# A change to a kernel

A Trainium2 kernel in raw Bass. Each change is traced through the code before it is run; then its result is given, and at the end why.

## The inputs

From the reference program:

~~~python
kernel_name = 'mk_gnn_preln_d1_gnn_r32_3cd6ac'
~~~

The reference program's inputs, by name, type and shape:

~~~text
x: float32 [50000, 512]
src: int32 [25000]
dst: int32 [25000]
edge_attr_20: float32 [25000, 20]
edge_attr_3: float32 [25000, 3]
edge_weight: float32 [25000]
L0_gnn_W_in2f_s: float32 [128, 128]
L0_gnn_W_in2f_v: float32 [128, 128]
L0_gnn_Wf1: float32 [20, 128]
L0_gnn_bf1: float32 [128]
L0_gnn_Wf2: float32 [128, 768]
L0_gnn_bf2: float32 [768]
L0_gnn_W1_s: float32 [256, 128]
L0_gnn_W1_v: float32 [256, 128]
L0_gnn_W2_s: float32 [128, 128]
L0_gnn_W2_v: float32 [128, 128]
~~~

## The kernel

This version passes the check below. Parts that the changes do not touch are left out, as marked.

~~~python
import math
from contextlib import ExitStack
import concourse.bass as bass
from concourse import mybir
F32 = mybir.dt.float32
I32 = mybir.dt.int32
BF16 = mybir.dt.bfloat16
ALU = mybir.AluOpType
ACT = mybir.ActivationFunctionType
P = 128
N_NODES = 50000
N_EDGES = 25000
D = 512
C = 128
N_RBF = 20
EPS = 1e-5
LOG2 = math.log(2.0)
Y0 = 1.0 / math.sqrt(4.0 * math.pi)
Y1_SCALE = math.sqrt(3.0 / (4.0 * math.pi))
RANK_TILES = -(-N_EDGES // P)
CHUNK = 7
N_CHUNKS = RANK_TILES // CHUNK
UNROLL = 4
UNITS = (4, 3)
LAG = 4
DIGIT = 256
HIGHS = N_NODES // DIGIT + 1
ACT_HIGHS = (1, 3, 5)
HIGH_SLOTS = 3
PAD_KEY = HIGHS * DIGIT - 1
ATTR = 4 + N_RBF
REC = 32
W_NODE, W_SOURCE, W_WEIGHT, W_VEC, W_RBF = 0, 1, 2, 3, 6
GROUP = 4
REAL = P - 1
N_GROUPS = -(-N_EDGES // (GROUP * REAL))
SORTED = RANK_TILES * P
PAD_ROWS = 11
N_ROWS = 1 + SORTED + PAD_ROWS * P
SKIP = 65536.0
SLOTS = 4
assert RANK_TILES % CHUNK == 0 and N_CHUNKS % UNROLL == 0 and N_GROUPS % SLOTS == 2
assert N_ROWS > GROUP * REAL * (N_GROUPS + 2) + 1
COPY_CHUNKS = 100
COPY_FIRST = 22
COPY_PER_CHUNK = 3
def at_least(eng, sem, value):
    if not (isinstance(value, int) and value <= 0):
        eng.wait_ge(sem, value)
def wait_apart(eng, sem, value, passed):
    eng.wait_ge(sem, value)
    eng.sem_inc(passed, 1)
def gnn_kernel(nc, x, src_cols, src_rows, dst_cols, attrs, w_in_s, w_in_v, wf1, bf1, wf2, bf2,
               w1_s, w1_v, w2_s, w2_v, out):
    table = nc.dram_tensor("records_by_node", [N_ROWS, REC], F32, kind="Internal").ap()
    ctx = ExitStack()
    with ctx:
        def sb(name, shape, dt=F32):
            return ctx.enter_context(nc.sbuf_tensor(name, shape, dt))
        def sem(name):
            return ctx.enter_context(nc.semaphore(name))
        ident = sb("ident", [P, P])
        ones_m = sb("ones_m", [P, P])
        after = sb("after", [P, P])
        before = sb("before", [P, UNITS[0] * P])
# ... lines 66 to 73 left out
        def part(room, start, *dims, dt=F32):
            per = 2 if dt == BF16 else 1
            flat = room[:, start:start + math.prod(dims) // per]
            if dt != F32:
                flat = flat.bitcast(dt)
            if len(dims) == 1:
                return flat
            names = "abcd"[:len(dims)]
            return flat.rearrange(f"p ({' '.join(names)}) -> p {' '.join(names)}", **dict(zip(names, dims)))
        TILE_KEYS = CHUNK * P
# ... lines 84 to 111 left out
        w_t = sb("w_t", [P, 2, C])
        wf1_sb = sb("wf1_sb", [N_RBF, C])
        bf1_sb = sb("bf1_sb", [P, 1])
        bf2_sb = sb("bf2_sb", [P, 4])
# ... lines 116 to 133 left out
        gsum = sb("gsum", [P, 2, 3, GROUP, C])
        sel = sb("sel", [P, 2, GROUP, P])
        ft_sb = sb("ft_sb", [N_RBF, GROUP * P])
        fa = sb("fa", [P, 3, GROUP * P])
        fr = sb("fr", [P, GROUP * P])
# ... lines 139 to 147 left out
        psum = [ctx.enter_context(nc.psum_tensor(f"bank{i}", [P, 512], F32)) for i in range(8)]
        FB = psum[0:4]
        b_sq, b_z, b_seg, b_s = psum[4:8]
        counts_ps, off_ps, look_ps = psum[0], psum[1], psum[2:6]
        S = {}
        for n in """keys_in iotas consts digits_made dig_made onehots_free onehots_made counts_upper counts_split
# ... lines 154 to 157 left out
                    stats_made mv_made mean_made var_made h_made g_first g_part pre_made
                    keyb_ready ft_ready h1_ready t_ready j_ready w_ready sq_ready z_ready seg_ready st_ready s2_ready
                    ft_copied h1_read f_exp f_ln t_copied w_copied sq_copied s_copied st_read b_exp b_ln
                    sel_made sel_done sp_done prod_done y_made v_added ssp_done s_added zeroed pool_passed dve_passed carried carry_start f_abs b_abs ys_made hirow_made""".split():
            S[n] = sem(n)
        chunk_keys = [sem(f"chunk_keys{h}") for h in range(2)]
# ... lines 164 to 169 left out
        SORT_LOOPS = N_CHUNKS // UNROLL
        N_LOOPS = N_GROUPS // SLOTS
        def steps(eng, step, first):
            for s in range(first, SLOTS):
                step(s, s // SLOTS, s % SLOTS)
            with eng.Fori(1, N_LOOPS) as i:
                for k in range(SLOTS):
                    step(SLOTS * i + k, i, k)
            for s in range(SLOTS * N_LOOPS, N_GROUPS):
                step(s, N_LOOPS, s % SLOTS)
        def loads(i, k, ahead, per):
            return per * 16 * (i + (k + ahead) // SLOTS + 1)
        block = ctx.enter_context(nc.Block())
        @block.sync
        def _(sp):
# ... lines 185 to 189 left out
            sp.dma_start(wf2_raw[:], wf2[:, 0:4 * C]).then_inc(S["weights_in"], 16)
            sp.dma_start(wf1_sb[:], wf1).then_inc(S["weights_in"], 16)
            sp.dma_start(bf1_sb[:], bf1.rearrange("(c a) -> c a", a=1)).then_inc(S["weights_in"], 16)
            for v in range(2):
# ... lines 194 to 198 left out
            def load_keys(c, h):
                sp.dma_start(keyrow[:, h, :], rows[:, bass.ds(c * TILE_KEYS, TILE_KEYS)].to_broadcast([P, TILE_KEYS])).then_inc(chunk_keys[h], 16)
            def load_recs(c, hh):
                sp.dma_start(recs[:, hh, :, 2:2 + ATTR], attr[:, bass.ds(c * CHUNK, CHUNK), :]).then_inc(chunk_recs[hh], 16)
# ... lines 203 to 209 left out
            def copy(c):
                sp.dma_start(o5[bass.ds(c * per, per), :], x5[bass.ds(c * per, per), :]).then_inc(S["copied"], 16)
            for c in range(COPY_FIRST):
                copy(c)
            def next_chunk(c, i, hh):
                sp.wait_ge(S["same_made"], (c - 1) * CHUNK + 2)
                load_keys(c, hh % 2)
                if not isinstance(i, int):
                    sp.wait_ge(chunk_out[hh], i * (16 * CHUNK))
                    load_recs(c, hh)
                for n in range(COPY_PER_CHUNK):
                    copy(c * COPY_PER_CHUNK + (COPY_FIRST + n - 2 * COPY_PER_CHUNK))
# ... lines 222 to 234 left out
            def load_rec(g, slot):
                src = bass.AP(table.tensor, g * (GROUP * REAL * REC), [[REC, P], [REAL * REC, GROUP], [1, REC + 1]])
                sp.dma_start(rec[:, slot, :, :], src).then_inc(rec_in[slot], 16)
            for g in range(SLOTS):
                load_rec(g, g)
            with sp.Fori(0, N_LOOPS) as i:
                for k in range(SLOTS):
                    s = SLOTS * i + k
                    sp.wait_ge(S["sel_done"], s + 1)
                    sp.wait_ge(S["ft_ready"], s + 1)
                    sp.wait_ge(S["scale_made"], 2 * s + 2)
# ... lines 246 to 251 left out
        def _(g):
            pool = nc.gpsimd
            pool.iota(iota_f[:], [[1, DIGIT]], base=0, channel_multiplier=0, allow_small_or_imprecise_dtypes=True).then_inc(S["iotas"], 1)
            pool.iota(iota_p[:], [[P, 2]], base=0, channel_multiplier=1, allow_small_or_imprecise_dtypes=True).then_inc(S["iotas"], 1)
            pool.memset(ones_m[:], 1.0).then_inc(S["consts"], 1)
            pool.memset(recs[:], 0.0).then_inc(S["consts"], 1)
# ... lines 258 to 279 left out
            def rows(b, slot):
                g.wait_ge(S["s_added"], b + 1)
                g.wait_ge(S["copied"], 16 * COPY_CHUNKS)
                g.sem_inc(S["pool_passed"], 1)
                for j in range(GROUP):
                    pool.indirect_dma_start(out, bass.IndirectOffsetOnAxis(ap=scat_i[:, slot, j:j + 1], axis=0),
                                            xs[:, slot, j, :], None, bounds_check=last_node, oob_is_err=False).then_inc(rows_out[slot], 16)
            def step(s, i, k):
                q = (k + 3) % SLOTS
                n = s + 3
                if n < N_GROUPS + 1 if isinstance(n, int) else True:
                    g.wait_ge(rec_in[q], loads(i, k, 3, 1))
                    at_least(g, S["t_ready"], 5 * s)
# ... lines 293 to 329 left out
                if not isinstance(p, int) or p < N_GROUPS:
# ... lines 331 to 344 left out
                    if not isinstance(p, int) or p >= 0:
                        z = (k + 2) % SLOTS
                        at_least(g, S["sel_done"], s + 1)
                        pool.tensor_tensor(scale[:, k % 2, :], newt[:, 3, 0:4], rec[:, z, :, W_WEIGHT], ALU.mult).then_inc(S["scale_made"], 1)
                        wait_apart(g, S["scale_made"], 2 * p + 1, S["pool_passed"])
# ... lines 350 to 355 left out
        def _(a):
# ... lines 357 to 361 left out
            def highs(tiles, slots, hh, n, free=None):
                for m, (j, slot) in enumerate(zip(tiles, slots)):
                    a.wait_ge(S["high_made"], n + m + 1)
                    act(high_far[:, slot, :], iota_b[:, 0:HIGHS], ACT.Abs, bias=dig[:, hh, 3, j:j + 1]).then_inc(S["high_far_made"], 1)
                for m, (j, slot) in enumerate(zip(tiles, slots)):
                    if free is not None:
                        a.wait_ge(S["onehots_free"], free + j + 1)
                    a.wait_ge(S["high_far_made"], n + m + 1)
                    act(onehot[:, j, 0, 0:HIGHS], high_far[:, slot, :], ACT.Relu, scale=-1.0, bias=1.0).then_inc(S["high_made"], 1)
# ... lines 371 to 380 left out
                    (m_a, wraw[:, 2, :], mix * Y0), (m_b, wraw[:, 3, :], mix * Y1_SCALE / math.sqrt(3.0)),
                    (w2_sb, wraw[:, 6, :], root))):
                act(dst[:], src, ACT.Copy, scale=factor).then_inc(S["weights_made"], 1)
            for v in range(2):
                for b in range(2):
                    cols = wf2_raw[:, 2 * C * v:2 * C * (v + 1)].rearrange("p (c a) -> p a c", a=2)[:, b, :]
                    act(wf2_sb[:, 2 * v + b, :], cols, ACT.Copy).then_inc(S["weights_made"], 1)
            a.wait_ge(S["weights_u"], 1)
            act(u_c[:], b_z[:, 0:C], ACT.Copy, scale=mix * root * Y1_SCALE).then_inc(S["weights_made"], 1)
            act(u_d[:], b_z[:, C:2 * C], ACT.Copy, scale=mix * root * Y0).then_inc(S["weights_made"], 1)
            def upper_counts(c, e):
                a.wait_ge(S["counts_moved"], 2 * c + e + 1)
                a.wait_ge(S["looked_up"], c * CHUNK + (UNITS[0] - UNITS[1] if e == 0 else UNITS[0]))
                act(counts_sb[:, e, 0, :, :], counts_ps[:].rearrange("p (a b) -> p a b", a=2), ACT.Copy).then_inc(S["counts_upper"], 1)
            def chunks(i, first=False):
                for hh in range(UNROLL):
                    c = UNROLL * i + hh
                    h = hh % 2
                    n = N_CHUNKS * len(ACT_HIGHS) + c * CHUNK
                    a.wait_ge(S["dig_made"], N_CHUNKS + c + 1)
                    if not (first and hh == 0):
                        a.wait_ge(S["counts_moved"], 2 * c)
                    highs((0, 1), (0, 1), hh, n)
                    upper_counts(c, 0)
                    highs((2, 3), (2, 3), hh, n + 2)
                    a.wait_ge(S["hirow_made"], c + 1)
                    at_least(a, S["high_t_made"], c)
                    act(high_far_t[:], hirow, ACT.Abs, bias=minus_p[:]).then_inc(S["high_t_far"], 1)
                    if not (first and hh == 0):
                        a.wait_ge(S["counts_moved"], 2 * c + 1)
                    highs((4, 5), (0, 1), hh, n + 4)
                    a.wait_ge(S["high_t_far"], c + 1)
                    act(onehot_t[:, h, 0, :], high_far_t[:], ACT.Relu, scale=-1.0, bias=1.0).then_inc(S["high_t_made"], 1)
                    upper_counts(c, 1)
                    highs((6,), (2,), hh, n + 6)
            chunks(0, first=True)
            with a.Fori(1, SORT_LOOPS) as i:
                chunks(i)
            def t_copy(f, i):
                a.wait_ge(S["t_ready"], 5 * f + i + 1)
                at_least(a, S["j_ready"], 5 * f)
                act(h_t[:, i, :], FB[(3 + i) % 4][:], ACT.Copy).then_inc(S["t_copied"], 1)
            def w_copy(f, i):
                bank, bias = ((0, 0), (1, 2), (3, 1), (1, 3))[i]
                a.wait_ge(S["w_ready"], 4 * f + i + 1)
                at_least(a, S["prod_done"], 6 * f)
                act(w_sb[:, i, :], FB[bank][:], ACT.Identity, bias=bf2_sb[:, bias:bias + 1]).then_inc(S["w_copied"], 1)
            def sq_copy(b, k, j):
                a.wait_ge(S["sq_ready"], 4 * b + j + 1)
                act(y[:, k % 2, j, 0:C], b_sq[:, 0:C], ACT.Copy).then_inc(S["ys_made"], 1)
                act(zq[:, j % 2, :], b_sq[:, C:2 * C], ACT.Copy).then_inc(S["sq_copied"], 1)
            def s_copy(b, j):
                a.wait_ge(S["seg_ready"], 4 * b + j + 1)
                at_least(a, S["st_ready"], b)
                act(s_sb[:, j, :], b_seg[:, 0:C], ACT.Copy).then_inc(S["s_copied"], 1)
            def carry(t, par, j):
                a.wait_ge(S["v_added"], t + 1)
                a.wait_ge(S["y_made"], t + 2)
                a.wait_ge(S["ys_made"], t + 2)
                act(y[0:1, par, j, :], b_seg[0:1, :], ACT.Copy).then_inc(S["carried"], 1)
            def normalise(p, z, tiles):
                a.wait_ge(S["mean_made"], p + 1)
                for j in tiles:
                    act(xg[:, z, j, :], xg[:, z, j, :], ACT.Relu, bias=minus_mean[:, j:j + 1]).then_inc(S["h_made"], 1)
            def step(s, i, k):
                b, f, n = s, s + 1, s + 3
                prep, early = (not isinstance(s, int) or 0 <= s + 2 < N_GROUPS), (not isinstance(s, int) or s + 3 < N_GROUPS)
                z = (k + 2) % SLOTS
                known = isinstance(s, int)
                back, front, pre = (not known or s >= 0), (not known or 0 <= s + 1 < N_GROUPS), (not known or s + 2 < N_GROUPS)
                if front:
                    a.wait_ge(S["ft_ready"], f + 1)
                    at_least(a, S["h1_ready"], f)
                    act(ft_sb[:], FB[1][0:N_RBF, :], ACT.Copy).then_inc(S["ft_copied"], 1)
                if back:
                    sq_copy(b, k, 0)
                if prep:
                    normalise(s + 2, z, (2,))
                if back:
                    carry(4 * b - 1, k % 2, 0)
                if front:
                    a.wait_ge(S["h1_ready"], f + 1)
                    at_least(a, S["f_exp"], f)
                    act(fa[:, 0, :], FB[2][:], ACT.Abs, bias=bf1_sb[:]).then_inc(S["f_abs"], 1)
                if back:
                    sq_copy(b, k, 1)
                if front:
                    at_least(a, S["sp_done"], f)
                    act(fr[:], FB[2][:], ACT.Relu, bias=bf1_sb[:]).then_inc(S["h1_read"], 1)
                    a.wait_ge(S["f_abs"], f + 1)
                    at_least(a, S["f_ln"], f)
                    act(fa[:, 1, :], fa[:, 0, :], ACT.Exp, scale=-1.0).then_inc(S["f_exp"], 1)
                if back:
                    s_copy(b, 0)
                if front:
                    t_copy(f, 0)
                    a.wait_ge(S["f_exp"], f + 1)
                    act(fa[:, 2, :], fa[:, 1, :], ACT.Ln, bias=1.0).then_inc(S["f_ln"], 1)
                if back:
                    carry(4 * b, k % 2, 1)
                if front:
                    t_copy(f, 1)
                    t_copy(f, 2)
                if back:
                    sq_copy(b, k, 2)
                    s_copy(b, 1)
                if prep:
                    normalise(s + 2, z, (3,))
                if back:
                    carry(4 * b + 1, k % 2, 2)
                if front:
                    t_copy(f, 3)
                    t_copy(f, 4)
                if front:
                    w_copy(f, 0)
                if back:
                    sq_copy(b, k, 3)
                if pre:
                    at_least(a, S["var_made"], s + 3)
                    a.wait_ge(S["squares"], 3 * n + 3)
                    at_least(a, S["rsq_made"], 2 * n)
                    act(rsq[:, 0, :], var[:], ACT.Ln).then_inc(S["rsq_made"], 1)
                    a.wait_ge(S["rsq_made"], 2 * n + 1)
                    at_least(a, S["newton"], 4 * n)
                    act(rsq[:, 1, :], rsq[:, 0, :], ACT.Exp, scale=-0.5).then_inc(S["rsq_made"], 1)
                if front:
                    w_copy(f, 1)
                if back:
                    s_copy(b, 2)
                    carry(4 * b + 2, k % 2, 3)
                if front:
                    w_copy(f, 2)
                if back:
                    s_copy(b, 3)
                    a.wait_ge(S["st_ready"], b + 1)
                    at_least(a, S["b_exp"], b)
                    act(ba[:, 0, :], b_s[:], ACT.Abs).then_inc(S["b_abs"], 1)
                    at_least(a, S["ssp_done"], b)
                    act(br[:], b_s[:], ACT.Relu).then_inc(S["st_read"], 1)
                if front:
                    w_copy(f, 3)
                if back:
                    a.wait_ge(S["b_abs"], b + 1)
                    at_least(a, S["b_ln"], b)
                    act(ba[:, 1, :], ba[:, 0, :], ACT.Exp, scale=-1.0).then_inc(S["b_exp"], 1)
                    a.wait_ge(S["b_exp"], b + 1)
                    act(ba[:, 2, :], ba[:, 1, :], ACT.Ln, bias=1.0).then_inc(S["b_ln"], 1)
                if early:
                    normalise(s + 3, (k + 3) % SLOTS, (0, 1))
            a.wait_ge(S["zeroed"], 2)
            a.wait_ge(S["carry_start"], 1)
            steps(a, step, -3)
        @block.tensor
        def _(pe):
            mm, tr = nc.tensor.matmul, nc.tensor.transpose
            def add_counts(slot):
                for c in range(2):
                    rows = min(HIGHS - P * c, P)
                    m = mm(counts_ps[0:rows, DIGIT * c:DIGIT * (c + 1)], onehot[:, slot, 0, P * c:P * c + rows], onehot[:, slot, 1, :],
                           start=False, stop=False, skip_group_check=True)
                return m
            pe.wait_ge(S["consts"], 7)
            pe.sem_inc(S["onehots_free"], CHUNK)
            pe.sem_inc(S["looked_up"], UNITS[0])
            mm(counts_ps[:, 0:DIGIT], zeros_b[:, 0:P], zeros_b[:], start=True, stop=False, skip_group_check=True)
            mm(counts_ps[:, DIGIT:2 * DIGIT], zeros_b[:, 0:P], zeros_b[:], start=False, stop=False, skip_group_check=True)
            with pe.Fori(0, N_CHUNKS) as i:
                for k in range(CHUNK):
                    pe.wait_ge(S["onehots_made"], i * CHUNK + k + 1)
                    if k in ACT_HIGHS:
                        pe.wait_ge(S["high_made"], i * len(ACT_HIGHS) + ACT_HIGHS.index(k) + HIGH_SLOTS + 1)
                    add_counts(k).then_inc(S["onehots_free"], 1)
            pe.wait_ge(S["weights_in"], 16 * 13)
            tr(b_sq[:, 0:C], wraw[:, 4, :], ident[:])
            tr(b_sq[:, C:2 * C], wraw[:, 5, :], ident[:]).then_inc(S["weights_t"], 1)
            pe.wait_ge(S["weights_tc"], 1)
            mm(b_z[:, 0:C], w_t[:, 0, :], wraw[:, 7, :], start=True, stop=True)
            mm(b_z[:, C:2 * C], w_t[:, 1, :], wraw[:, 7, :], start=True, stop=True).then_inc(S["weights_u"], 1)
            pe.wait_ge(S["totals_made"], 1)
            mm(off_ps[:, 0:1], after[:], row_total[:, 0:1], start=True, stop=True)
            mm(off_ps[:, 1:2], after[:], row_total[:, 1:2], start=True, stop=False)
            mm(off_ps[:, 1:2], ones_m[:], row_total[:, 0:1], start=False, stop=True).then_inc(S["offsets_made"], 1)
            pe.wait_ge(S["base_made"], 1)
            mm(counts_ps[:], ident[:], base.rearrange("p a b -> p (a b)"), start=True, stop=False, skip_group_check=True).then_inc(S["counts_moved"], 1)
            with pe.Fori(0, SORT_LOOPS) as i:
                for hh in range(UNROLL):
                    for e, start in enumerate((0, UNITS[0])):
                        tiles = range(start, start + UNITS[e])
                        pe.wait_ge(S["counts_split"], 2 * (UNROLL * i + hh) + e + 1)
                        for j in tiles:
                            pe.wait_ge(S["onehots_made"], RANK_TILES + (UNROLL * i + hh) * CHUNK + j + 1)
                            pe.wait_ge(S["high_made"], N_CHUNKS * len(ACT_HIGHS) + (UNROLL * i + hh) * CHUNK + j + HIGH_SLOTS + 1)
                            m = add_counts(j)
                        m.then_inc(S["counts_moved"], 1)
                        if e == 0:
                            pe.wait_ge(S["onehot_t_made"], UNROLL * i + hh + 1)
                            pe.wait_ge(S["high_t_made"], UNROLL * i + hh + 1)
                        for j in tiles:
                            k = hh * CHUNK + j
                            pe.wait_ge(S["look_free"], i * (UNROLL * CHUNK) + k + 1)
                            for c in range(2):
                                for bits in range(2):
                                    m = mm(look_ps[k % 4][:, 0:DIGIT], onehot_t[:, hh % 2, c, j * P:(j + 1) * P], counts_sb[:, e, bits, c, :],
                                           start=(c == 0 and bits == 0), stop=(c == 1 and bits == 1))
                            m.then_inc(S["looked_up"], 1)
            tile = [slice(j * P, (j + 1) * P) for j in range(GROUP)]
            def scalars_out(b):
                pe.wait_ge(S["ssp_done"], b + 1)
                pe.wait_ge(S["st_read"], b + 1)
                for j in range(GROUP):
                    m = mm(b_s[:, tile[j]], ssp_t[:, tile[j]], w2_sb[:], start=True, stop=True)
                m.then_inc(S["s2_ready"], 1)
            def step(s, i, k):
                b, f = s, s + 1
                known = isinstance(s, int)
                back, front = (not known or s >= 0), (not known or 0 <= s + 1 < N_GROUPS)
                q = (k + 1) % SLOTS
                fp, bp = (k + 1) % 2, k % 2
                def t_item(n):
                    bank = FB[(3 + n) % 4]
                    for j in range(GROUP):
                        if n == 4:
                            src = gsum[:, fp, 2, j, :]
                        elif n == 0:
                            src = xg[:, q, j, 0:C]
                        else:
                            src = xg[:, q, j, C:D].rearrange("p (c i) -> p i c", i=3)[:, n - 1, :]
                        m = tr(bank[:, tile[j]], src, ident[:])
                    m.then_inc(S["t_ready"], 1)
                def w_item(n):
                    bank, col = ((0, 0), (1, 2), (3, 1), (1, 3))[n]
                    mm(FB[bank][:], wf2_sb[:, col, :], sp_t[:], start=True, stop=True).then_inc(S["w_ready"], 1)
                def j_item(bank, w, n):
                    mm(FB[bank][:], w[:], h_t[:, n, :], start=True, stop=True).then_inc(S["j_ready"], 1)
                def scalar_messages(j):
                    at_least(pe, S["sq_copied"], 4 * b + j)
                    mm(b_sq[:, 0:C], prod[:, bp, 0, tile[j]], m_a[:], start=True, stop=False)
                    mm(b_sq[:, 0:C], prod[:, bp, 2, tile[j]], m_b[:], start=False, stop=True)
                    mm(b_sq[:, C:2 * C], prod[:, bp, 1, tile[j]], u_c[:], start=True, stop=True).then_inc(S["sq_ready"], 1)
                def vector_messages(j):
                    at_least(pe, S["y_made"], 4 * b + j)
                    for c in range(3):
                        m = mm(b_z[:, c * C:(c + 1) * C], prod[:, bp, 3 + c, tile[j]], u_d[:], start=True, stop=True)
                    m.then_inc(S["z_ready"], 1)
                def segment(j):
                    pe.wait_ge(S["y_made"], 4 * b + j + 1)
                    pe.wait_ge(S["carried"], 4 * b + j + 1)
                    mm(b_seg[:], sel[:, bp, j, :], y[:, bp, j, :], start=True, stop=True).then_inc(S["seg_ready"], 1)
                if front:
                    pe.wait_ge(rec_in[q], loads(i, k, 1, 1))
                    at_least(pe, S["w_copied"], 4 * f)
                    for j in range(GROUP):
                        m = tr(FB[1][0:N_RBF, tile[j]], rec[:, q, j, W_RBF:W_RBF + N_RBF], ident[:])
                    m.then_inc(S["ft_ready"], 1)
                if not known or s >= 1:
                    scalars_out(b - 1)
                if front:
                    at_least(pe, S["prod_done"], 6 * f)
                    for j in range(GROUP):
                        m = tr(FB[0][:, tile[j]], rec[:, q, j, W_NODE:W_NODE + 1].to_broadcast([P, P]), ident[:])
                    m.then_inc(S["keyb_ready"], 1)
                if back:
                    pe.wait_ge(S["prod_done"], 6 * b + 6)
                    scalar_messages(0)
                    vector_messages(0)
                if front:
                    pe.wait_ge(S["ft_copied"], f + 1)
                    mm(FB[2][:], wf1_sb[:], ft_sb[:], start=True, stop=True).then_inc(S["h1_ready"], 1)
                if back:
                    scalar_messages(1)
                if front:
                    pe.wait_ge(S["pre_made"], 4 * f + 4)
                    t_item(0)
                if back:
                    vector_messages(1)
                    pe.wait_ge(S["sel_done"], b + 1)
                    segment(0)
                if front:
                    pe.wait_ge(S["sel_made"], 4 * f + 4)
                    t_item(1)
                    pe.wait_ge(S["ft_copied"], f + 1)
                    t_item(2)
                if back:
                    scalar_messages(2)
                    vector_messages(2)
                    segment(1)
                if front:
                    pe.wait_ge(S["h1_read"], f + 1)
                    t_item(3)
                    pe.wait_ge(S["t_copied"], 5 * f + 1)
                    t_item(4)
                    pe.wait_ge(S["sp_done"], f + 1)
                    pe.wait_ge(S["t_copied"], 5 * f + 2)
                    w_item(0)
                if back:
                    scalar_messages(3)
                    vector_messages(3)
                if front:
                    pe.wait_ge(S["t_copied"], 5 * f + 3)
                    w_item(1)
                if back:
                    segment(2)
                if front:
                    pe.wait_ge(S["t_copied"], 5 * f + 4)
                    j_item(2, w_a, 0)
                    pe.wait_ge(S["t_copied"], 5 * f + 5)
                    w_item(2)
                    pe.wait_ge(S["w_copied"], 4 * f + 1)
                    j_item(0, w_b, 4)
                if back:
                    segment(3)
                    pe.wait_ge(S["s_copied"], 4 * b + 4)
                    at_least(pe, S["s_added"], b)
                    for j in range(GROUP):
                        m = tr(b_s[:, tile[j]], s_sb[:, j, :], ident[:])
                    m.then_inc(S["st_ready"], 1)
                if front:
                    pe.wait_ge(S["w_copied"], 4 * f + 2)
                    w_item(3)
                    pe.wait_ge(S["prod_done"], 6 * f + 2)
                    j_item(2, w_b, 1)
                    pe.wait_ge(S["w_copied"], 4 * f + 3)
                    j_item(3, w_b, 2)
                    pe.wait_ge(S["prod_done"], 6 * f + 3)
                    j_item(0, w_b, 3)
            pe.wait_ge(S["weights_made"], 11)
            mm(b_seg[:, 0:DIGIT], zeros_b[:, 0:P], zeros_b[:], start=True, stop=True)
            mm(b_seg[:, DIGIT:2 * DIGIT], zeros_b[:, 0:P], zeros_b[:], start=True, stop=True).then_inc(S["carry_start"], 1)
            steps(pe, step, -1)
            scalars_out(N_GROUPS - 1)
        @block.vector
        def _(d):
            v = nc.vector
            d.sem_inc(S["look_free"], len(look_ps))
            d.sem_inc(S["same_made"], 2)
            d.wait_ge(S["keys_in"], 32)
            v.tensor_single_scalar(digit_i[:, 0, :], key_i[:], 8, ALU.arith_shift_right).then_inc(S["digits_made"], 1)
            v.tensor_single_scalar(digit_i[:, 1, :], key_i[:], DIGIT - 1, ALU.bitwise_and).then_inc(S["digits_made"], 1)
            d.wait_ge(S["iotas"], 2)
            v.tensor_copy(iota_b[:], iota_f[:]).then_inc(S["digits_made"], 1)
            v.tensor_copy(digits[:, 2, 0:RANK_TILES], key_i[:]).then_inc(S["digits_made"], 1)
            d.wait_ge(S["digits_made"], 4)
            v.tensor_copy(digits[:, 0:2, 0:RANK_TILES], digit_i[:]).then_inc(S["digits_made"], 1)
            v.tensor_scalar(minus_p[:], iota_p[:, 0:1], -1.0, None, ALU.mult).then_inc(S["digits_made"], 1)
            d.wait_ge(S["digits_made"], 5)
            v.tensor_scalar(digits[:, 3, 0:RANK_TILES], digits[:, 0, 0:RANK_TILES], -1.0, None, ALU.mult).then_inc(S["digits_made"], 1)
            d.wait_ge(S["digits_made"], 7)
            v.tensor_copy(digits[:, :, RANK_TILES:RANK_TILES + CHUNK], digits[:, :, 0:CHUNK]).then_inc(S["digits_made"], 1)
            v.tensor_copy(dig[:, 0, :, :], digits[:, :, 0:CHUNK]).then_inc(S["dig_made"], 1)
            d.wait_ge(S["digits_made"], 8)
            def next_digits(c, hh):
                v.tensor_copy(dig[:, (hh + 1) % UNROLL, :, :], digits[:, :, bass.ds((c + 1) * CHUNK, CHUNK)]).then_inc(S["dig_made"], 1)
            def onehots(hh, j, high):
                if high:
                    v.tensor_scalar(onehot[:, j, 0, 0:HIGHS], iota_b[:, 0:HIGHS], dig[:, hh, 0, j:j + 1], None, ALU.is_equal)
                v.tensor_scalar(onehot[:, j, 1, :], iota_b[:], dig[:, hh, 1, j:j + 1], None, ALU.is_equal).then_inc(S["onehots_made"], 1)
            with d.Fori(0, SORT_LOOPS) as i:
                for hh in range(UNROLL):
                    c = UNROLL * i + hh
                    next_digits(c, hh)
                    d.wait_ge(S["dig_made"], c + 1)
                    for j in range(CHUNK):
                        d.wait_ge(S["onehots_free"], c * CHUNK + j + 1)
                        onehots(hh, j, j not in ACT_HIGHS)
            d.wait_ge(S["onehots_free"], RANK_TILES + CHUNK)
            v.tensor_copy(count.rearrange("p a b -> p (a b)"), counts_ps[:]).then_inc(S["hist_step"], 1)
            d.wait_ge(S["hist_step"], 1)
            d.wait_ge(S["consts"], 7)
            for c in range(2):
                v.tensor_tensor_scan(upto[:, c, :], before[:, 0:DIGIT], count[:, c, :], 0.0, ALU.mult, ALU.add).then_inc(S["hist_step"], 1)
            d.wait_ge(S["hist_step"], 3)
            v.tensor_copy(row_total[:], upto[:, :, DIGIT - 1]).then_inc(S["totals_made"], 1)
            d.wait_ge(S["totals_made"], 1)
            v.tensor_tensor(upto, upto, count, ALU.subtract).then_inc(S["hist_step"], 1)
            d.wait_ge(S["offsets_made"], 1)
            v.tensor_scalar(row_base[:], off_ps[:, 0:2], 1.0, None, ALU.add).then_inc(S["hist_step"], 1)
            d.wait_ge(S["hist_step"], 5)
            for c in range(2):
                m = v.tensor_scalar(base[:, c, :], upto[:, c, :], row_base[:, c:c + 1], None, ALU.add)
            m.then_inc(S["base_made"], 1)
            def look(bank, slot, hh, j, t):
                d.wait_ge(S["looked_up"], t + 1 + UNITS[0])
                d.wait_ge(S["look_free"], t - 2 + len(look_ps) + 1)
                v.scalar_tensor_tensor(out=junk_look[:, slot, :], in0=iota_f[:], scalar=dig[:, hh, 1, j:j + 1],
                                       in1=look_ps[bank][:, 0:DIGIT], op0=ALU.is_equal, op1=ALU.mult,
                                       accum_out=looked[:, hh % 2, j:j + 1]).then_inc(S["look_free"], 1)
            def places(c, hh):
                h = hh % 2
                d.wait_ge(S["look_free"], (c + 1) * CHUNK + len(look_ps))
                v.tensor_tensor(place[:], looked[:, h, :], same[:, h, :], ALU.add).then_inc(S["place_summed"], 1)
                d.wait_ge(S["place_summed"], c + 1)
                v.tensor_copy(place_i[:, hh, :], place[:]).then_inc(S["places_made"], 1)
            def chunks(i, first=False):
                for hh in range(UNROLL):
# ... lines 775 to 786 left out
                    for j in range(CHUNK):
                        k = hh * CHUNK + j
                        t = c * CHUNK + j
                        e = int(j >= UNITS[0])
                        r = j - e * UNITS[0]
                        if r == 0 and not (first and hh == 0):
                            d.wait_ge(S["counts_moved"], 2 * c + e)
                        onehots(hh, j, False)
                        d.wait_ge(S["same_made"], t + 1)
                        v.scalar_tensor_tensor(out=junk_same[:, k % 2, 0:(r + 1) * P], in0=keyrow[:, h, (j - r) * P:(j + 1) * P], scalar=dig[:, hh, 2, j:j + 1],
                                               in1=before[:, (UNITS[0] - 1 - r) * P:UNITS[0] * P], op0=ALU.is_equal, op1=ALU.mult,
                                               accum_out=same[:, h, j:j + 1]).then_inc(S["same_made"], 1)
                        if not (first and k < LAG):
                            kk = (k - LAG) % (UNROLL * CHUNK)
                            look(kk % 4, kk % 2, kk // CHUNK, kk % CHUNK, t - LAG)
                        if r == 0:
                            d.wait_ge(S["counts_upper"], 2 * c + e + 1)
                            v.tensor_tensor(counts_sb[:, e, 1, :, :], counts_ps[:].rearrange("p (a b) -> p a b", a=2),
                                            counts_sb[:, e, 0, :, :], ALU.subtract).then_inc(S["counts_split"], 1)
                        if j == LAG - 1 and not (first and hh == 0):
                            places(c - 1, (hh - 1) % UNROLL)
            chunks(0, first=True)
            with d.Fori(1, SORT_LOOPS) as i:
                chunks(i)
            for k in range(UNROLL * CHUNK - LAG, UNROLL * CHUNK):
                look(k % 4, k % 2, k // CHUNK, k % CHUNK, RANK_TILES - UNROLL * CHUNK + k)
            places(N_CHUNKS - 1, UNROLL - 1)
            def add_scalars(b, slot):
                d.wait_ge(S["s2_ready"], b + 1)
                v.tensor_tensor(xs[:, slot, :, 0:C], b_s[:].rearrange("p (g c) -> p g c", g=GROUP), xs[:, slot, :, 0:C], ALU.add).then_inc(S["s_added"], 1)
            def step(s, i, k):
                b, f, p = s, s + 1, s + 2
                known = isinstance(s, int)
                back, front, pre = (not known or s >= 0), (not known or 0 <= s + 1 < N_GROUPS), (not known or 0 <= s + 2 < N_GROUPS)
                early = not known or s + 3 < N_GROUPS
                fp, bp = (k + 1) % 2, k % 2
                q, z = (k + 1) % SLOTS, (k + 2) % SLOTS
                hv = [xg[:, z, j, C:D].rearrange("p (c i) -> p i c", i=3) for j in range(GROUP)]
                def combine(j):
                    d.wait_ge(S["z_ready"], 4 * b + j + 1)
                    d.wait_ge(S["sq_copied"], 4 * b + j + 1)
                    for c in range(3):
                        m = v.scalar_tensor_tensor(out=y[:, bp, j, (c + 1) * C:(c + 2) * C], in0=zq[:, j % 2, :], scalar=unit[:, k, j, c:c + 1],
                                                   in1=b_z[:, c * C:(c + 1) * C], op0=ALU.mult, op1=ALU.add)
                    m.then_inc(S["y_made"], 1)
                def add_vectors(j):
                    if j == 0:
                        d.wait_ge(xs_in[k], loads(i, k, 0, GROUP))
                    d.wait_ge(S["s_copied"], 4 * b + j + 1)
                    xv = xs[:, k, j, C:D].rearrange("p (c i) -> p i c", i=3)
                    v.tensor_tensor(xv, b_seg[:, C:D].rearrange("p (i c) -> p i c", i=3), xv, ALU.add).then_inc(S["v_added"], 1)
                def product(n, bank, w):
                    v.tensor_tensor(prod[:, fp, n, :], FB[bank][:], w_sb[:, w, :], ALU.mult).then_inc(S["prod_done"], 1)
                def projected(c):
                    for j in range(GROUP):
                        if c == 2:
                            d.wait_ge(S["g_part"], 4 * p + j + 1)
                        v.scalar_tensor_tensor(out=gsum[:, bp, c, j, :], in0=hv[j][:, c, :], scalar=unit[:, z, j, c:c + 1],
                                               in1=gsum[:, bp, c - 1, j, :], op0=ALU.mult, op1=ALU.add).then_inc(S["pre_made"] if c == 2 else S["g_part"], 1)
                def statistics(tiles):
                    for j in tiles:
                        v.bn_stats(stats[:, j, :], xg[:, (k + 3) % SLOTS, j, :]).then_inc(S["stats_made"], 1)
                def next_product(n, bank, w):
                    d.wait_ge(S["j_ready"], 5 * f + (1, 1, 2, 3, 4, 5)[n])
                    if n < 4:
                        d.wait_ge(S["w_copied"], 4 * f + n + 1)
                    product(n, bank, w)
                def selection(tiles):
                    for j in tiles:
                        v.tensor_scalar(sel[:, fp, j, :], FB[0][:, j * P:(j + 1) * P], rec[:, q, j, W_NODE:W_NODE + 1],
                                        scale[:, fp, j:j + 1], ALU.is_equal, ALU.mult).then_inc(S["sel_made"], 1)
                if not known or s >= 1:
                    add_scalars(b - 1, (k - 1) % SLOTS)
                if front:
                    d.wait_ge(S["keyb_ready"], f + 1)
                    d.wait_ge(S["scale_made"], 2 * f + 2)
                    at_least(d, S["seg_ready"], 4 * (f - 1))
                    selection((0, 1))
                if back:
                    combine(0)
                if front:
                    selection((2, 3))
                    d.wait_ge(S["sel_made"], 4 * f + 4)
                    v.tensor_copy(sel[:, fp, :, 0:1], sel[:, fp, :, P - 1:P]).then_inc(S["sel_done"], 1)
                if pre:
                    d.wait_ge(S["mv_made"], 4 * p + 4)
                    d.wait_ge(S["newton"], 4 * (s + 3))
                    v.tensor_scalar(var[:, 0:4], mv[:, :, 1], EPS, None, ALU.add).then_inc(S["var_made"], 1)
                if back:
                    combine(1)
                    add_vectors(0)
                if front:
                    d.wait_ge(S["f_ln"], f + 1)
                    at_least(d, S["w_ready"], 4 * f)
                    v.scalar_tensor_tensor(out=sp_t[:], in0=fr[:], scalar=-LOG2, in1=fa[:, 2, :], op0=ALU.add, op1=ALU.add).then_inc(S["sp_done"], 1)
                if early:
                    d.wait_ge(xg_in[(k + 3) % SLOTS], loads(i, k, 3, GROUP))
                    at_least(d, S["mv_made"], 4 * (p + 1))
                    statistics((0, 1))
                if back:
                    combine(2)
                    add_vectors(1)
                if early:
                    statistics((2, 3))
                if pre:
                    d.wait_ge(S["unit_made"], p + 1)
                    at_least(d, S["t_ready"], 5 * (p - 1))
                    d.wait_ge(S["h_made"], 4 * p + 4)
                    v.tensor_tensor(gsum[:, bp, 0, :, :], xg[:, z, :, C:D].rearrange("p g (c i) -> p g i c", i=3)[:, :, 0, :],
                                    unit[:, z, :, 0:1].to_broadcast([P, GROUP, C]), ALU.mult).then_inc(S["g_first"], 1)
                if back:
                    combine(3)
                    add_vectors(2)
                if early:
                    at_least(d, S["var_made"], p + 1)
                    wait_apart(d, S["stats_made"], 4 * (p + 1) + 4, S["dve_passed"])
                    for j in range(GROUP):
                        v.bn_aggr(mv[:, j, :], stats[:, j, :]).then_inc(S["mv_made"], 1)
                if pre:
                    d.wait_ge(S["g_first"], p + 1)
                    projected(1)
                if early:
                    at_least(d, S["h_made"], 4 * (p + 1))
                    d.wait_ge(S["mv_made"], 4 * (p + 1) + 4)
                    v.tensor_scalar(minus_mean[:], mv[:, :, 0], -1.0, None, ALU.mult).then_inc(S["mean_made"], 1)
                if front:
                    at_least(d, S["z_ready"], 4 * (f - 1))
                    next_product(0, 2, 0)
                    next_product(1, 2, 1)
                    next_product(2, 0, 2)
                if back:
                    add_vectors(3)
                if pre:
                    projected(2)
                if front:
                    next_product(3, 2, 3)
                if back:
                    d.wait_ge(S["b_ln"], b + 1)
                    at_least(d, S["s2_ready"], b)
                    v.scalar_tensor_tensor(out=ssp_t[:], in0=br[:], scalar=-LOG2, in1=ba[:, 2, :], op0=ALU.add, op1=ALU.add).then_inc(S["ssp_done"], 1)
                if front:
                    next_product(4, 3, 3)
                    next_product(5, 0, 3)
            steps(d, step, -3)
            add_scalars(N_GROUPS - 1, (N_GROUPS - 1) % SLOTS)
_OUTS = [((N_NODES, D), "float32")]
def kernel(**inputs):
    import numpy as _np
    import concourse.bacc as _bacc
    from concourse import mybir as _mybir
    from concourse.bass_utils import run_bass_kernel_spmd as _run
    a = {k: _np.asarray(v) for k, v in inputs.items()}
    pad = RANK_TILES * P - N_EDGES
    src = _np.concatenate([a["src"].astype(_np.int32), _np.full(pad, PAD_KEY, _np.int32)]).reshape(P, RANK_TILES)
    dst = _np.concatenate([a["dst"].astype(_np.int32), _np.zeros(pad, _np.int32)]).reshape(P, RANK_TILES)
    attrs = _np.concatenate([a["edge_weight"][:, None], a["edge_attr_3"], a["edge_attr_20"]], axis=1)
    attrs = _np.concatenate([attrs, _np.ones((pad, ATTR), _np.float32)]).reshape(P, RANK_TILES * ATTR)
    given = {
# ... lines 945 to 949 left out
    for name, value in given.items():
        value = _np.ascontiguousarray(value)
        arrays[f"in_{name}_dram"] = value
        args.append(nc.dram_tensor(f"in_{name}_dram", value.shape, _mybir.dt.from_np(value.dtype), kind="ExternalInput").ap())
    for i, (shape, dtype) in enumerate(_OUTS):
        dt = _mybir.dt.from_np(_np.dtype(dtype))
        args.append(nc.dram_tensor(f"out_{i}_dram", shape, dt, kind="ExternalOutput").ap())
# ... lines 957 to 960 left out
~~~

## The check

Each version is built for the chip and then run in the instruction-level simulator with its race detector on. The run must end, and the outputs must be finite and agree with the reference within bounds. A version can fail by a data race, a semaphore race, a deadlock, NaN or inf, wrong values, a read of memory that it has not written, or a refusal by the build. The simulator fills memory that was never written with NaN and refuses most reads of bytes that still belong to an earlier tile. The race detector takes semaphore waits and drains, with what follows from them, as order. Queue order serves between TensorE's matmuls and transposes, except in the row-tile case below; on another engine it does not order a compute instruction's write after an earlier compute instruction's read, whatever the distance. It also counts as data races, when nothing orders them, two engines on one PSUM bank and 32-partition quadrant, reads included; two matmuls from different row tiles of one tiling mode into one bank and quadrant; and two Pool instructions in which different Q7 cores both read or both write the same 16 partitions, the cores being counted from each operand's start partition. A wait on an engine's compute instruction covers its earlier compute instructions. Most reads of SBUF or PSUM bytes last written under another tensor's name are refused, padding included.

## Change 1, to the kernel above

~~~diff
--- before.py
+++ after.py
@@ -452,30 +452,29 @@
                     a.wait_ge(S["ft_ready"], f + 1)
                     at_least(a, S["h1_ready"], f)
                     act(ft_sb[:], FB[1][0:N_RBF, :], ACT.Copy).then_inc(S["ft_copied"], 1)
-                if back:
-                    sq_copy(b, k, 0)
-                if prep:
-                    normalise(s + 2, z, (2,))
-                if back:
-                    carry(4 * b - 1, k % 2, 0)
                 if front:
                     a.wait_ge(S["h1_ready"], f + 1)
                     at_least(a, S["f_exp"], f)
                     act(fa[:, 0, :], FB[2][:], ACT.Abs, bias=bf1_sb[:]).then_inc(S["f_abs"], 1)
-                if back:
-                    sq_copy(b, k, 1)
-                if front:
                     at_least(a, S["sp_done"], f)
                     act(fr[:], FB[2][:], ACT.Relu, bias=bf1_sb[:]).then_inc(S["h1_read"], 1)
+                if back:
+                    sq_copy(b, k, 0)
+                if front:
                     a.wait_ge(S["f_abs"], f + 1)
                     at_least(a, S["f_ln"], f)
                     act(fa[:, 1, :], fa[:, 0, :], ACT.Exp, scale=-1.0).then_inc(S["f_exp"], 1)
                 if back:
-                    s_copy(b, 0)
-                if front:
-                    t_copy(f, 0)
+                    sq_copy(b, k, 1)
+                    carry(4 * b - 1, k % 2, 0)
+                if front:
                     a.wait_ge(S["f_exp"], f + 1)
                     act(fa[:, 2, :], fa[:, 1, :], ACT.Ln, bias=1.0).then_inc(S["f_ln"], 1)
+                    t_copy(f, 0)
+                if back:
+                    s_copy(b, 0)
+                if prep:
+                    normalise(s + 2, z, (2,))
                 if back:
                     carry(4 * b, k % 2, 1)
                 if front:
@@ -635,6 +634,8 @@
                 if not known or s >= 1:
                     scalars_out(b - 1)
                 if front:
+                    pe.wait_ge(S["ft_copied"], f + 1)
+                    mm(FB[2][:], wf1_sb[:], ft_sb[:], start=True, stop=True).then_inc(S["h1_ready"], 1)
                     at_least(pe, S["prod_done"], 6 * f)
                     for j in range(GROUP):
                         m = tr(FB[0][:, tile[j]], rec[:, q, j, W_NODE:W_NODE + 1].to_broadcast([P, P]), ident[:])
@@ -643,10 +644,6 @@
                     pe.wait_ge(S["prod_done"], 6 * b + 6)
                     scalar_messages(0)
                     vector_messages(0)
-                if front:
-                    pe.wait_ge(S["ft_copied"], f + 1)
-                    mm(FB[2][:], wf1_sb[:], ft_sb[:], start=True, stop=True).then_inc(S["h1_ready"], 1)
-                if back:
                     scalar_messages(1)
                 if front:
                     pe.wait_ge(S["pre_made"], 4 * f + 4)
@@ -685,10 +682,12 @@
                     j_item(2, w_a, 0)
                     pe.wait_ge(S["t_copied"], 5 * f + 5)
                     w_item(2)
+                if back:
+                    segment(3)
+                if front:
                     pe.wait_ge(S["w_copied"], 4 * f + 1)
                     j_item(0, w_b, 4)
                 if back:
-                    segment(3)
                     pe.wait_ge(S["s_copied"], 4 * b + 4)
                     at_least(pe, S["s_added"], b)
                     for j in range(GROUP):
@@ -861,13 +860,11 @@
                     d.wait_ge(S["keyb_ready"], f + 1)
                     d.wait_ge(S["scale_made"], 2 * f + 2)
                     at_least(d, S["seg_ready"], 4 * (f - 1))
-                    selection((0, 1))
-                if back:
-                    combine(0)
-                if front:
-                    selection((2, 3))
+                    selection(range(GROUP))
                     d.wait_ge(S["sel_made"], 4 * f + 4)
                     v.tensor_copy(sel[:, fp, :, 0:1], sel[:, fp, :, P - 1:P]).then_inc(S["sel_done"], 1)
+                if back:
+                    combine(0)
                 if pre:
                     d.wait_ge(S["mv_made"], 4 * p + 4)
                     d.wait_ge(S["newton"], 4 * (s + 3))
~~~

### Trace

1. Hunks in order.
   - ACT `step`: `fa[:, 0, :]` Abs and `fr` Relu (both read `FB[2]`) move ahead of `sq_copy(b, k, 0)`. `sq_copy(b, k, 1)`, `carry(4 * b - 1, ...)`, Ln, `t_copy(f, 0)`, `s_copy(b, 0)` and `normalise(.., (2,))` are reordered.
   - PE, two hunks: the h1 matmul into `FB[2]` moves from after `vector_messages(0)` to before `at_least(pe, S["prod_done"], 6 * f)`.
   - PE: `segment(3)` (bank `b_seg`) moves before the `w_copied` 4f+1 wait and `j_item(0, w_b, 4)`.
   - DVE: all four `selection` tiles and `sel_done` precede `combine(0)`.

2. ACT order: can it lock up? At s=5 (b=5, f=6), Abs waits `h1_ready` 7. PE reaches that matmul after `scalars_out(4)`, which needs `ssp_done` 5 and `st_read` 5, both from step 4, and after `ft_copied` 7, which ACT has just issued. Relu waits `sp_done` 6, from DVE step 4. `sq_copy(b, k, 1)` needs `sq_ready` 22, and PE's `scalar_messages(1)` needs only `sq_copied` 21 from `sq_copy(b, k, 0)`. `carry(19, ..)` needs `v_added` 20 (step 4), `y_made` 21 and `ys_made` 21, all reachable. `t_copy(f, 0)` needs `t_ready` 31, behind `pre_made` 28 from DVE step 4. No cycle.

3. Does the later `s_copy(b, 0)` block anything? It needs `seg_ready` 21; `segment(0)` needs `carried` 21, issued earlier on ACT than this copy. DVE's `add_vectors(0)` waits `s_copied` 21, and ACT needs no DVE result after that point before it issues the copy. Closed.

4. DVE selection: `keyb_ready` f+1 comes from PE before its back work. `scale_made` 2f+2 comes from Pool's preceding step, gated by `sel_done` s. The WAR on `sel[:, fp]` keeps `at_least(d, S["seg_ready"], 4 * (f - 1))`. The printed lines close this one.

5. `segment(3)`: it waits `y_made` 4b+4 and `carried` 4b+4. `carry(4 * b + 2, k % 2, 3)` follows `w_copy(f, 1)` and `s_copy(b, 2)`, and needs `v_added` 4b+3, which DVE issues before its products. Neither needs `j_item(0, w_b, 4)`. The old `b_seg` readers, `s_copy(b, 2)`, `add_vectors(2)` and the carry, all lie under the `carried` wait. Closed.

6. The h1 matmul: who last read `FB[2]`? `t_copy(f, 3)` reads it, then products 0 and 1, then `next_product(3, 2, 3)`, which consumes `j_item(2, w_b, 1)` and raises `prod_done` to 6f'+4 for the previous group f'. Formerly `at_least(pe, S["prod_done"], 6 * f)` stood before the h1 matmul and covered that read. Now it follows. Does another wait stand in?

7. Middle trip, s=5: the previous group is f'=5, and its product 3 runs in DVE step 4. `scalars_out(4)` waits `ssp_done` 5, incremented in DVE step 4 after `next_product(3, 2, 3)`. A wait on an engine's compute instruction covers its earlier compute instructions, so the read is ordered. The same holds for each s >= 1, the last front trip s=48 included.

8. First trips. PE starts at s=-1 (f=0), with no earlier group product. At its end PE waits `prod_done` 2 before `j_item(2, w_b, 1)`, then `prod_done` 3 before `j_item(0, w_b, 3)`. The read by product 3 is the fourth increment, so PE has not waited for it.

9. s=0 (b=0, f=1): `if not known or s >= 1` is false, so `scalars_out` is skipped. PE waits `rec_in[1]` 16 (an initial load with no wait of its own), `w_copied` 4, and `ft_copied` 2, then writes `FB[2]`. Do these imply `prod_done` 4? `w_copy(0, 3)` waits `w_ready` 4 and `prod_done` 0 only. `ft_copied` 2 waits `ft_ready` 2 and `h1_ready` 1. ACT's last wait in step -1 is `mean_made` 3 from `normalise(2, ..)`; DVE raises it before `next_product(0, 2, 0)`. Of the other step -1 waits, `squares` 9, `newton` 8 and `var_made` 2 guard the Ln and Exp of `rsq`. Pool's producer lines are partly left out, but DVE itself waits `newton` 8 before its products of step -1, so that one cannot depend on them; the `squares` lines are not visible.

10. Is overlap also real in time? After product 2 gives `prod_done` 3, DVE runs the four ops of `projected(2)` before product 3. PE meanwhile needs one `j_item`, four small transposes and an ACT copy to reach the h1 matmul. DVE reading and TensorE writing all 128 partitions of `FB[2]` are unordered. The Trainium skill's PSUM page says a TensorE write and VectorE read on the same bank and quadrant need a semaphore guard; the `prod_done` 6 wait now comes one instruction group too late.

11. Weighing: the reordered ACT, selection and segment work closes on its semaphores. The gap at s=0 between `next_product(3, 2, 3)` of group 0 and the h1 matmul of group 1 exists on every schedule. Stale or overwritten values could follow, but the unordered access is met first. The forecast is a data race on `FB[2]`.

Verdict before the run: it fails with a data race (chance of passing: 5 in 100).

### Result

The version failed with a data race.

~~~text
PsumBankConflict: PSUM bank conflict (core 0): PE WRITE(bank2) and the earlier DVE READ(bank2) both use PSUM bank 2, partitions 0-31, and nothing orders them: the earlier instruction is DVE instruction #1250 and engine PE is only synchronized with DVE instructions through #1245.
Prior Instruction I-5950 : DVE TensorTensor wait:S[w_copied]>=4 out=[dt.float32@prod_room_set+1536:[[6144, 128], [1, 512]]] in=[dt.float32@bank2_set:[[512, 128], [1, 512]], dt.float32@w_sb_set+1536:[[2048, 128], [1, 512]]] op=AluOpType.mult  update:S[prod_done]++1
Current Instruction I-3711 :  PE Matmult wait:S[ft_copied]>=2 out=[dt.float32@bank2_set:[[512, 128], [1, 512]]] in=[dt.float32@ft_sb_set:[[512, 20], [1, 512]], dt.float32@wf1_sb_set:[[128, 20], [1, 128]]] start_tensor_calc=True stop_tensor_calc=True tile_size=(32, 128) tile_position=(0, 0)  update:S[h1_ready]++1
~~~

## Trying a fix

Steps 8 and 9 found it: I-5950 is product 3 of group 0, the fourth `prod_done` increment, and I-3711 is group 1's h1 matmul, holding `ft_copied` 2. PE knows DVE through #1245, not #1250. The matmul needs `prod_done` 6f-2 first; `keyb_ready` transposes keep 6f.

~~~diff
--- before.py
+++ after.py
@@ -636,4 +636,5 @@
                 if front:
                     pe.wait_ge(S["ft_copied"], f + 1)
+                    at_least(pe, S["prod_done"], 6 * f - 2)
                     mm(FB[2][:], wf1_sb[:], ft_sb[:], start=True, stop=True).then_inc(S["h1_ready"], 1)
                     at_least(pe, S["prod_done"], 6 * f)
~~~

For f=0 the count is -2 and no wait is emitted; for f=1 it is 4, exactly product 3, and later groups follow the same six-increment pattern. That product belongs to DVE step s-1 and needs only earlier PE and ACT work, so the added wait closes no cycle. Products 4 and 5 use banks 3 and 0. The remaining risk is a second fault in the reordered ACT or DVE work, partly tied to left-out Pool lines. Chance of passing: 88 in 100.

The patched version passed the check.

The run confirms that waiting for product 3 orders the bank 2 read, and that the reordered work passes the check; the patched version was not run on a chip. The patch cures the fault. From s=1 on `scalars_out(b - 1)` already gives that order, so only s=0 gains any. The forecast's "needs only earlier PE and ACT work" is false: before product 3 DVE also waits on `newton`, for one, which the printed ACT, PE and DVE lines do not raise.

## Why change 1 failed

The rule is in the check and the Trainium skill's PSUM page: two engines on one PSUM bank and quadrant must be ordered.

Before the change, `at_least(pe, S["prod_done"], 6 * f)` stood ahead of the `FB[2]` matmul and covered the read on every trip, the first ones included.

On a chip nothing orders the pair either. If they overlap, the page gives `PSUM_COLLISION`, status 1004 and wrong reads; whether they do overlap is not run.

The trace in hindsight. Steps 6 to 9 decided it, and they hold. Step 10's four ops of `projected(2)` agree with the gap from #1245 to #1250.

Step 9 left the `squares` producer open because its lines are left out; the message, with PE synchronised only through #1245, settles that nothing there orders the read. The patched version supports the closures in steps 2 to 5, since it keeps those reorderings and passes. In step 4 the Pool line that raises `scale_made` to 2f+2 is left out, so the printed lines close only the `sel` reuse. The trace named no second fault, and none showed. Actual overlap in time remains not run.

To carry over. When a matmul is moved ahead of a wait, find the last reader of its bank and the semaphore count of that read, then check the first trips separately, where a conditional block such as `scalars_out` that covers the later trips is skipped.
